# A change to a kernel

A Trainium2 kernel in Tile. Each change is traced through the code before it is run; then its result is given, and at the end why.

## The inputs

From the reference program:

~~~python
kernel_name = 'mk_decoder_preln_d4_seqx_r4_38baa7'
~~~

The reference program's inputs, by name, type and shape:

~~~text
x: float32 [16, 128, 256]
ctx_768: float32 [16, 128, 192]
L0_attn_Wq: float32 [256, 256]
L0_attn_bq: float32 [256]
L0_attn_Wk: float32 [256, 256]
L0_attn_bk: float32 [256]
L0_attn_Wv: float32 [256, 256]
L0_attn_bv: float32 [256]
L0_attn_Wo: float32 [256, 256]
L0_attn_bo: float32 [256]
L0_xattn_Wq: float32 [256, 256]
L0_xattn_bq: float32 [256]
L0_xattn_Wk: float32 [192, 256]
L0_xattn_bk: float32 [256]
L0_xattn_Wv: float32 [192, 256]
L0_xattn_bv: float32 [256]
L0_xattn_Wo: float32 [256, 256]
L0_xattn_bo: float32 [256]
L0_xattn_ln_gamma: float32 [256]
L0_xattn_ln_beta: float32 [256]
L0_ffn_Wr: float32 [256, 32]
L0_ffn_br: float32 [32]
L0_ffn_Wg_s: float32 [256, 128]
L0_ffn_bg_s: float32 [128]
L0_ffn_Wu_s: float32 [256, 128]
L0_ffn_bu_s: float32 [128]
L0_ffn_Wd_s: float32 [128, 256]
L0_ffn_bd_s: float32 [256]
L0_ffn_Wg: float32 [32, 256, 128]
L0_ffn_bg: float32 [32, 128]
L0_ffn_Wu: float32 [32, 256, 128]
L0_ffn_bu: float32 [32, 128]
L0_ffn_Wd: float32 [32, 128, 256]
L0_ffn_bd: float32 [32, 256]
L1_attn_W_q: float32 [256, 256]
L1_attn_W_k: float32 [256, 256]
L1_attn_W_v: float32 [256, 256]
L1_attn_W_o: float32 [256, 256]
L1_attn_centers: float32 [16, 64, 16]
L1_attn_log_scales: float32 [16, 64]
L1_attn_amplitudes: float32 [16, 64]
L1_xattn_Wq: float32 [256, 1024]
L1_xattn_Wk: float32 [192, 1024]
L1_xattn_Wv: float32 [192, 1024]
L1_xattn_Wo: float32 [1024, 256]
L1_xattn_bo: float32 [256]
L1_ffn_w_gate: float32 [1024, 256]
L1_ffn_w_up: float32 [1024, 256]
L1_ffn_w_down: float32 [256, 1024]
L2_attn_norm_w: float32 [256]
L2_attn_out_w_blk: float32 [256, 512]
L2_attn_out_b_blk: float32 [256]
L2_attn_f_in_w: float32 [1288, 256]
L2_attn_f_conv_w: float32 [768, 4]
L2_attn_f_conv_b: float32 [768]
L2_attn_f_dt_bias: float32 [8]
L2_attn_f_A_log: float32 [8]
L2_attn_f_D: float32 [8]
L2_attn_f_gnorm_w: float32 [512]
L2_attn_f_out_w: float32 [256, 512]
L2_attn_b_in_w: float32 [1288, 256]
L2_attn_b_conv_w: float32 [768, 4]
L2_attn_b_conv_b: float32 [768]
L2_attn_b_dt_bias: float32 [8]
L2_attn_b_A_log: float32 [8]
L2_attn_b_D: float32 [8]
L2_attn_b_gnorm_w: float32 [512]
L2_attn_b_out_w: float32 [256, 512]
L2_xattn_Wq: float32 [256, 512]
L2_xattn_Wk: float32 [192, 512]
L2_xattn_Wv: float32 [192, 512]
L2_xattn_Wout: float32 [512, 256]
L2_xattn_bout: float32 [256]
L2_ffn_Wg: float32 [256, 8]
L2_ffn_W1: float32 [8, 256, 512]
L2_ffn_W2: float32 [8, 512, 256]
L3_attn_proj_w: float32 [256, 256]
L3_attn_proj_b: float32 [256]
L3_attn_wq: float32 [16, 16, 16]
L3_attn_wk: float32 [16, 16, 16]
L3_xattn_Wq: float32 [256, 512]
L3_xattn_Wk: float32 [192, 512]
L3_xattn_Wv: float32 [192, 512]
L3_xattn_Wo: float32 [512, 256]
L3_xattn_bo: float32 [256]
L3_ffn_W_fc: float32 [1024, 256]
L3_ffn_b_fc: float32 [1024]
L3_ffn_A_fc: float32 [16, 256]
L3_ffn_B_fc: float32 [1024, 16]
L3_ffn_W_proj: float32 [256, 1024]
L3_ffn_b_proj: float32 [256]
L3_ffn_A_proj: float32 [16, 1024]
L3_ffn_B_proj: float32 [256, 16]
~~~

## The kernel

This version passes the check below. Parts that the changes do not touch are left out, as marked.

~~~python
import inspect
from contextlib import ExitStack
import concourse.bass as bass
import concourse.tile as tile
from concourse import bass_isa, mybir
from concourse.masks import make_identity
from concourse._compat import with_exitstack
F = mybir.dt.float32
BF = mybir.dt.bfloat16
U32 = mybir.dt.uint32
AF = mybir.ActivationFunctionType
ALU = mybir.AluOpType
AX = mybir.AxisListType
PSUM = bass.MemoryType.PSUM
P = 128
B = 16
T = B * P
DM = 256
DC = 192
NG = 4
GB = B // NG
GT = GB * P
# ... lines 23 to 25 left out
class Decoder:
# ... lines 27 to 31 left out
        self.wp = pool("weights", 1)
        self.hp = pool("hidden", 1)
# ... lines 34 to 46 left out
        self.ident = const.tile([P, P], F, tag="ident", name="ident")
# ... lines 48 to 52 left out
        self.eps = const.tile([P, 1], F, tag="eps", name="eps")
        nc.gpsimd.memset(self.eps, EPS)
        self.tri = {}
        for name, step, mult in (("up", 1, -1), ("low", -1, 1)):
# ... lines 57 to 70 left out
        self.bc = const.tile([P, a["bcast"].shape[1]], F, tag="bcast", name="bcast")
# ... lines 72 to 76 left out
        self.ps = self.psum.enter_context(self.tc.tile_pool(name="psum", bufs=1, space=PSUM))
    def close_psum(self):
        self.psum.close()
    def b1(self, name="b1"):
        return self.ps.tile([P, 512], F, tag="b1", name=name, bufs=4)
    def b2(self, name="b2"):
        return self.ps.tile([P, 1024], F, tag="b2", name=name, bufs=2)
    def small(self, shape, name, dt=F, bufs=None):
        return self.sm.tile(shape, dt, tag=f"{name}_{'x'.join(map(str, shape))}", name=name, bufs=bufs)
    def evac(self, out, in_):
        self.flip ^= 1
        if self.flip:
            self.nc.vector.tensor_copy(out, in_)
        else:
            self.nc.scalar.copy(out, in_)
    def slot(self, shape, name):
        return self.wp.tile(shape, F, tag="w8", name=name, bufs=7)
    def load_into(self, dst, key):
        src = self.a[key]
        rows = src.shape[0]
# ... lines 97 to 101 left out
        rows, n = self.a[key].shape
# ... lines 103 to 110 left out
    def row(self, key):
        r = self.wp.tile([1, DM], F, tag="row", name=key, bufs=6)
        self.nc.sync.dma_start(out=r, in_=self.a[key])
        return r
# ... lines 115 to 124 left out
    def mm(self, out, pairs, bias=None):
        n = len(pairs)
        for i, (lhsT, rhs) in enumerate(pairs):
            self.nc.tensor.matmul(out, lhsT, rhs, start=i == 0, stop=i == n - 1 and bias is None)
        if bias is not None:
            self.nc.tensor.matmul(out, self.ones[0:1, 0 : out.shape[0]], bias, start=False, stop=True)
# ... lines 131 to 134 left out
    def transpose_group(self, src, dst, width=DM, shift=None):
# ... lines 136 to 143 left out
    def rsqrt(self, out, in_, scale=1.0):
        self.nc.scalar.activation(out, in_, AF.Sqrt, bias=self.eps[:, 0:1], scale=scale)
        self.nc.vector.reciprocal(out, out)
    def norm_tokens(self, src, dst, engine=None):
        nc = self.nc
        st = self.small([P, GB, 6], "bnst")
        mv = self.small([P, GB, 2], "bnmv")
        rs = self.small([P, GB], "rstd")
# ... lines 152 to 159 left out
    def layernorm(self, g, engine=None):
# ... lines 161 to 164 left out
        hT = self.hp.tile([P, 2, GT], F, tag="hT", name="hT", bufs=5)
        self.transpose_group(h, hT, shift=shift)
# ... lines 167 to 178 left out
        po = self.b1("proj")[:, 0:DM]
# ... lines 180 to 190 left out
    def pinned(self, *a, **k):
        self.tc.keep_in_program_order(self.nc.tensor.matmul(*a, **k))
    def pinned_transpose(self, out, in_):
        self.tc.keep_in_program_order(self.nc.tensor.transpose(out, in_, self.ident))
    def values32(self, wk, pairs, bias, products=None):
# ... lines 196 to 199 left out
        ps = self.b1("v")[:, 0:DM]
# ... lines 201 to 209 left out
        for ps in tiles:
# ... lines 211 to 253 left out
        for i, st in enumerate(tiles):
# ... lines 255 to 267 left out
        ps = self.b1("o16")
# ... lines 269 to 281 left out
        ps = self.b1("o16t")
        for n in range(4):
            self.pinned_transpose(ps[:, n * P : (n + 1) * P], o[:, n * P : (n + 1) * P])
        po = ps.rearrange("p (h d) -> p h d", h=16)
# ... lines 286 to 292 left out
        ps = self.b1("ctr")[:, 0:DM]
# ... lines 294 to 298 left out
        ps = self.b1("proj")[:, 0:DM]
# ... lines 300 to 310 left out
        whole = not inspect.isgeneratorfunction(prologue)
# ... lines 312 to 350 left out
    def normalize(self, c, po, heads, d, eps=None):
# ... lines 352 to 421 left out
        rows, qps, norms = {}, [], {}
        def stats(gs):
            n = len(gs)
            bs = self.small([P, GB, 6], "bnst")
            mv = self.small([P, n, GB, 2], "l1mv")
            rs = self.small([P, n, GB], "l1rs")
            for i, g in enumerate(gs):
                for t in range(GB):
                    nc.vector.bn_stats(bs[:, t, :], self.x[g][:, t, :])
                    nc.vector.bn_aggr(mv[:, i, t, :], bs[:, t, :])
            self.rsqrt(rs, mv[:, :, :, 1])
            for i, g in enumerate(gs):
                rows[g] = mv[:, i], rs[:, i]
        def products(out, pairs):
            for i, (l, r) in enumerate(pairs):
                self.pinned(out, l, r, start=i == 0, stop=i == len(pairs) - 1)
# ... lines 438 to 449 left out
                sq = self.hp.tile([P, 2, GT], F, tag="hT", name="ksq", bufs=5)
                hT = self.hp.tile([P, 2, GT], F, tag="hT", name="hT", bufs=5)
# ... lines 452 to 462 left out
                def turned():
                    for k in range(2):
                        ps = self.b1("tr")
                        for t in range(GB):
                            self.pinned_transpose(ps[:, T4(t)], h[:, t, k * P : (k + 1) * P])
                        self.evac(hT[:, k, :], ps)
# ... lines 469 to 570 left out
        st = self.small([P, GB, 6], "bnst")
        mv = self.small([P, GB, 2], "bnmv")
        rs = self.small([P, GB], "rstd")
# ... lines 574 to 587 left out
        hT = self.hp.tile([P, 2, GT], F, tag="hT", name="hT", bufs=5)
# ... lines 589 to 596 left out
        E, K = 32, 8
# ... lines 598 to 670 left out
                gs = wk.tile([P, GT], F, tag="gs", name="gs", bufs=3)
# ... lines 672 to 674 left out
            def second(e, g, gs):
                pd = self.b2("down").rearrange("p (t d) -> p t d", t=GB)
                for t in range(GB):
                    self.pinned(pd[:, t, :], gs[:, t * P : (t + 1) * P], ws[e][:, 2, :], start=True, stop=True)
                if e < 0:
                    nc.vector.tensor_tensor(self.x[g], self.x[g], pd, ALU.add)
                    return
                for t in range(GB):
                    o = (g * GB + t) * E + e
                    xt = self.x[g][:, t, :]
                    nc.vector.scalar_tensor_tensor(xt, pd[:, t, :], w_all[:, o : o + 1], xt, ALU.mult, ALU.add)
# ... lines 686 to 712 left out
        S = lambda t: slice(t * P, (t + 1) * P)
        R = lambda j: slice(32 * j, 32 * j + 32)
# ... lines 715 to 734 left out
            def products(out, pairs):
                for i, (l, r) in enumerate(pairs):
                    self.pinned(out, l, r, start=i == 0, stop=i == len(pairs) - 1)
# ... lines 738 to 750 left out
                hT = self.hp.tile([P, 2, GT], F, tag="hT", name="hT", bufs=5)
# ... lines 752 to 914 left out
    def xattn64(self, H, names, bias, tag, begin=None):
# ... lines 916 to 920 left out
        R = lambda j: slice(64 * j, 64 * j + 64)
        S = lambda t: slice(t * P, (t + 1) * P)
        units = [(g, n, t) for g in range(NG) for n in range(H // 8) for t in range(GB)]
        with self.tc.tile_pool(name=tag, bufs=1) as wk:
# ... lines 925 to 930 left out
                kb = self.hp.tile([P, 4, GT], BF, tag="hT", name="kb", bufs=5)
# ... lines 932 to 977 left out
            def scores(s, t):
                st = self.b2("st64").rearrange("p (j i q) -> p j i q", j=2, i=4)
# ... lines 980 to 992 left out
            pick = wk.tile([P, 2, 32], F, tag="pick", name="pick")
# ... lines 994 to 998 left out
            nc.gpsimd.affine_select(
                out=spread.rearrange("p i j d -> p (i j) d"),
                in_=self.ones[:, 0:64].unsqueeze(1).to_broadcast([P, 8, 64]),
                pattern=[[-32, 4], [-1, 2], [0, 64]],
                compare_op=ALU.is_equal,
                fill=0.0,
                base=0,
                channel_multiplier=1,
            )
            def sums(e):
                ps = self.b1("d64")[:, 0:P]
                for j in range(2):
                    for i in range(4):
                        self.pinned(ps[32 * i : 32 * i + 32, :], pick[:, j, :], e[:, j, i, :], start=j == 0, stop=j == 1)
                r = wk.tile([P, P], F, tag="r64", name="r64", bufs=2)
                nc.vector.reciprocal(r, ps)
                return r
            def values(v, e, r):
                po, ps = self.b1("o64"), self.b1("rb64")
                for i in range(4):
                    for j in range(2):
                        self.pinned(po[R(j), S(i)], v[:, 2 * i + j, :], e[:, j, i, :], start=i == 0, stop=i == 3)
                for i in range(4):
                    self.pinned(
                        ps[:, S(i)], spread[:, i].rearrange("p j d -> p (j d)"), r, start=i == 0, stop=i == 3
                    )
                rb = wk.tile([P, 512], F, tag="rb64", name="rb64", bufs=2)
                nc.scalar.copy(rb, ps)
                cT = wk.tile([P, 512], F, tag="cT", name="cT", bufs=2)
                nc.vector.tensor_tensor(cT, po, rb, ALU.mult)
                return cT
            def project(g, n, t, cT):
                ps = self.b1("proj")[:, 0:DM]
                for i in range(4):
                    self.pinned(ps, cT[:, S(i)], wo[:, 4 * n + i, :], start=i == 0, stop=i == 3)
                self.add_x(g, t, ps)
            state = {0: prologue(0, 0)}
            nm = maxima(state[0], 0)
# ... lines 1037 to 1042 stand in the diff
                    t = units[m][2]
                    st = scores(state[m // GB], t)
                if 0 < m <= N:
                    k = m - 1
                    cTs[k] = values(state[k // GB][4][units[k][2]], es.pop(k), r)
                if m < N:
# ... lines 1049 to 1055 stand in the diff
                for work in beside.get(m, ()):
                    work()
    def l1_xattn(self):
        self.xattn64(16, [f"L1_xattn_{n}" for n in ("Wq", "Wk", "Wv", "Wo")], "L1_xattn_bo", "l1x", self.l1_ffn_begin)
    def scale8(self, src, unit, name):
        nc = self.nc
        nc.vector.tensor_reduce(unit, src, AX.X, ALU.max, apply_absolute_value=True)
        nc.vector.tensor_scalar(unit, unit, 1e-5, 1.0 / 127.0, ALU.max, ALU.mult)
        q = self.small([P, src.shape[1]], name)
        nc.vector.reciprocal(q, unit)
        return q
    def l1_ffn_begin(self):
        nc = self.nc
        ws = [self.load(f"L1_ffn_{n}") for n in ("w_gate", "w_up", "w_down")]
        flats = [w.rearrange("p c n -> p (c n)") for w in ws]
        vals = self.wp.tile([P, 12], F, tag="l1f", name="l1f")
        mean, part, wsc = vals[:, 0:3], vals[:, 3:6], vals[:, 6:9]
        both = [vals[:, 9:10], vals[:, 10:11]]
        for t, v in zip(both, (MAGIC, -MAGIC)):
            nc.gpsimd.memset(t, v)
        st = {"mean": mean, "up": both[0], "down": both[1], "sg": {}, "hT": []}
        self.l1f = st
# ... lines 1078 to 1100 left out
        hs = {}
        def stats(gs):
            n = len(gs)
            bs = self.small([P, GB, 6], "bnst")
            mv = self.small([P, n, GB, 2], "l1mv")
            rs = self.small([P, n, GB], "l1rs")
            for i, g in enumerate(gs):
                for t in range(GB):
                    nc.vector.bn_stats(bs[:, t, :], self.x[g][:, t, :])
                    nc.vector.bn_aggr(mv[:, i, t, :], bs[:, t, :])
            self.rsqrt(rs, mv[:, :, :, 1])
            for i, g in enumerate(gs):
                hs[g] = mv[:, i], rs[:, i]
        def rows(g):
            mv, rs = hs[g]
            h = self.hp.tile([P, GB, DM], F, tag="h", name="h", bufs=2)
            for t in range(GB):
                nc.vector.tensor_scalar(
                    h[:, t, :], self.x[g][:, t, :], mv[:, t, 0:1], rs[:, t : t + 1], ALU.subtract, ALU.mult
                )
            ds = self.small([P, GB], "l1ds")
            q = self.scale8(h, ds, "l1q")
            for t in range(GB):
                nc.vector.tensor_scalar(h[:, t, :], h[:, t, :], q[:, t : t + 1], MAGIC, ALU.mult, ALU.add)
            sg = self.small([P, 2, GB], "l1sg")
            for i in range(2):
                nc.vector.tensor_scalar(sg[:, i, :], ds, mean[:, i : i + 1], None, ALU.mult)
            st["sg"][g] = sg
            hs[g] = h
        def turn(g):
            if g % 2 == 0:
                st["hT"].append(self.hp.tile([P, 2, 2, GT], BF, tag="hT", name="hTb", bufs=5))
# ... lines 1133 to 1136 left out
                nc.vector.tensor_scalar(st["hT"][g // 2][:, g % 2, k, :], ps, -MAGIC, None, ALU.add)
        st["last"] = [lambda: stats([3]), lambda: rows(3), lambda: turn(3)]
        at = lambda f, *a: lambda: f(*a)
# ... lines 1140 to 1157 left out
        wg, wu, wd = f["w"]
# ... lines 1159 to 1177 left out
                nc.gpsimd.tensor_scalar(dy, dy, f["mean"][:, 2:3], None, ALU.mult)
                return dy, q
            def turned(y):
                yT = wk.tile([P, 8, P], BF, tag="yT", name="yT", bufs=3)
                for n in range(2):
                    ps = self.b1("ytr")
                    for k in range(4):
                        o = (4 * n + k) * P
                        self.pinned_transpose(ps[:, k * P : (k + 1) * P], y[:, 0, o : o + P])
                    nc.scalar.activation(
                        yT[:, 4 * n : 4 * n + 4, :].rearrange("p c n -> p (c n)"), ps, AF.Identity, bias=f["down"]
                    )
                return yT
# ... lines 1191 to 1212 left out
    def l2_attn(self):
        nc = self.nc
        CH, NH = 768, 8
# ... lines 1216 to 1224 left out
        S = lambda t: slice(t * P, (t + 1) * P)
        R = lambda j: slice(32 * j, 32 * j + 32)
        with self.tc.tile_pool(name="l2a", bufs=1) as wk:
# ... lines 1228 to 1239 left out
            each = wk.tile([P, NH], F, tag="each", name="each")
# ... lines 1241 to 1245 left out
            da = self.hp.tile([P, 2, B, 32], F, tag="hT", name="da", bufs=5)
# ... lines 1247 to 1277 left out
                hT = self.hp.tile([P, 2, GT], F, tag="hT", name="hT", bufs=5)
# ... lines 1279 to 1357 left out
            def products(u):
                ps = self.b1("cb")
                for t in range(GB):
                    self.pinned(ps[:, S(t)], u.xs[:, 4, S(t)], u.xs[:, 5, S(t)], start=True, stop=True)
                u.cb = wk.tile([P, GB, P], F, tag="cbm", name="cbm", bufs=2)
                copy(u.cb.rearrange("p t n -> p (t n)"), ps)
# ... lines 1364 to 1434 left out
            def project(u, t):
                ps = self.b1("proj")[:, 0:DM]
                for c in range(4):
                    self.pinned(ps, u.z[:, c, S(t)], pw[:, u.i, c, :], start=c == 0, stop=c == 3)
                return ps
# ... lines 1440 to 1507 left out
            last, ys = None, None
            for m in range(M):
                after = Unit(m + 1) if m + 1 < M else None
                ws = decays(u, 0)
# ... lines 1512 to 1514 left out
                xt = by_token(u, 0)
# ... lines 1516 to 1521 left out
                po = []
                if last:
                    mean = length(last)
# ... lines 1525 to 1527 left out
                    po = [project(last, t) for t in range(2)]
# ... lines 1529 to 1533 left out
                ys = outputs(u, 0, ws, xd)
# ... lines 1535 to 1542 left out
                ws = decays(u, 1)
                xt = by_token(u, 1)
# ... lines 1545 to 1548 left out
                if after:
                    next(cs)
                    channel(after, 1)
                    gate(after, 0)
                    silu(after, 4)
                    channel(after, 2)
                    gate(after, 1)
# ... lines 1556 to 1558 left out
                    gate(after, 2)
                    silu(after, 1)
                    silu(after, 2)
                    gate(after, 3)
                    silu(after, 3)
                ys = outputs(u, 1, ws, xd)
                last, u = u, after
            gated(last, 1, ys)
            squares(last, 1)
            po = [project(last, t) for t in range(2)]
            mean = length(last)
            next(mean)
            next(mean)
            for t in range(GB):
                add(last, t, po[t] if t < 2 else project(last, t))
    def l2_xattn(self):
        self.xattn64(8, [f"L2_xattn_{n}" for n in ("Wq", "Wk", "Wv", "Wout")], "L2_xattn_bout", "l2x", self.l2_ffn_begin)
# ... lines 1576 to 1656 stand in the diff
            number = tile_([1, NB], "number", I32)
            nc.gpsimd.iota(number, pattern=[[1, NB]], base=0, channel_multiplier=0)
            numberf = tile_([1, NB], "numberf")
            nc.gpsimd.tensor_copy(numberf, number)
            run = [tile_([P, 8 + B, E], f"run{i}", BF) for i in range(2)]
            for r in run:
                nc.gpsimd.memset(r[:, 0:8, :], 0.0)
# ... lines 1664 to 1739 stand in the diff
            nc.vector.scalar_tensor_tensor(flat(score), flat(sel), -1.0, flat(score), ALU.add, ALU.add)
            nc.vector.tensor_reduce(m, score, AX.X, ALU.max)
            nc.vector.tensor_scalar(m, m, 0.0, 2.0, ALU.is_ge, ALU.mult)
            nc.vector.tensor_tensor(other, p3, bcast(m), ALU.subtract)
            nc.vector.tensor_tensor(score, score, other, ALU.max)
            gate = tile_([P, B], "gate")
            nc.vector.tensor_reduce(gate, score, AX.X, ALU.max)
            nc.vector.tensor_tensor(score, score, bcast(gate), ALU.is_equal)
            nc.vector.tensor_tensor(score, score, over_t(eight), ALU.mult)
# ... lines 1749 to 1755 stand in the diff
            nc.vector.tensor_scalar(nb, nb, -MAGIC, None, ALU.add)
            own = self.small([P, E], "own8")
            nc.vector.tensor_copy(own, nb)
            for i, k in enumerate((1, 2, 4)):
                src, dst = ends[i % 2], ends[1 - i % 2]
                nc.vector.tensor_tensor(dst[:, 4:], src[:, 4:], src[:, 4 - k : 4 + E - k], ALU.add)
            end = ends[1][:, 4:]
# ... lines 1763 to 1773 stand in the diff
                end[0:1, :].unsqueeze(1).to_broadcast([1, NB, E]),
                numberf.unsqueeze(2).to_broadcast([1, NB, E]),
                ALU.is_le,
            )
            eb = tile_([1, NB], "eb")
            nc.vector.tensor_reduce(eb, done, AX.X, ALU.add)
# ... lines 1780 to 1812 stand in the diff
                    self.pinned_transpose(ps[:, k * P : (k + 1) * P], hbs[-(-b // 4)][:, (b - 1) % 4 if b else 0, k * P : (k + 1) * P])
                hTs[b] = wk.tile([P, 2, P], F, tag="hTs", name="hTs", bufs=3)
                nc.vector.tensor_copy(hTs[b].rearrange("p c n -> p (c n)"), ps)
            def first_product(b):
                ps = self.b1("h1")
                hT = hTs.pop(b)
                for k in range(2):
                    self.pinned(ps, hT[:, k, :], ws[b][0][:, k, :], start=k == 0, stop=k == 1)
                y = wk.tile([P, 512], F, tag="y", name="y", bufs=2)
                nc.scalar.activation(y, ps, AF.Gelu)
                return y
            def turn(b, y):
                ps = self.b1("ytr")
                for c in range(4):
                    self.pinned_transpose(ps[:, c * P : (c + 1) * P], y[:, c * P : (c + 1) * P])
                yTs[b] = wk.tile([P, 4, P], F, tag="yT", name="yT", bufs=2)
                nc.vector.tensor_copy(yTs[b].rearrange("p c n -> p (c n)"), ps)
            def second_product(b):
                po = self.b1("h2")[:, 0:DM]
                yT = yTs.pop(b)
                for c in range(4):
# ... lines 1834 to 1840 stand in the diff
                if b + 1 < NB:
                    fetch(b + 1)
                y = first_product(b)
                if b + 1 < NB:
                    tokens(b + 1)
                if b:
# ... lines 1847 to 1859 stand in the diff
        G = lambda g: slice(g * GT, (g + 1) * GT)
        orders = []
        for j in range(4):
            q, k = [0, 0, 0, 1, 1, 1, 2], [0, 1, 2, 0, 1, 2, 0]
# ... lines 1864 to 1868 left out
        wqk = self.slot([P, 2, 2, P], "wqk")
        for i, n in enumerate(("L3_wq_heads", "L3_wk_heads")):
            self.load_into(wqk[:, i], n)
        pT = [self.slot([P, T], "pT") for _ in range(2)]
        es = [self.slot([P, 4, GT], "e") for _ in range(3)]
        parts = self.tc.dram_tile([3, 2, 2 * P, T], BF, name="parts")
        row1 = self.tc.dram_tile([64, P], BF, name="row1")
        shifts = [self.tc.dram_tile([8, P], BF, name=f"shifts{i}") for i in range(4)]
        def pinned(*a, **k):
            self.tc.keep_in_program_order(nc.tensor.matmul(*a, **k))
        def turned(*a):
            self.tc.keep_in_program_order(nc.tensor.transpose(*a))
        def moved(queue, **k):
            self.tc.keep_in_program_order(queue.dma_start(**k))
        with self.tc.tile_pool(name="l3a", bufs=1) as wk:
# ... lines 1884 to 1889 left out
            onesb = wk.tile([64, P], BF, tag="onesb", name="onesb")
# ... lines 1891 to 1911 left out
                ss = [self.hp.tile([P, 2, 2, GT], BF, tag="hT", name="parts", bufs=5) for _ in range(2)]
# ... lines 1913 to 1928 left out
            hTs = {}
            def transposed(g):
                h = self.layernorm(g)
                hT = self.hp.tile([P, 2, GT], F, tag="hT", name="hT", bufs=5)
# ... lines 1933 to 1939 left out
            def project(g):
                ps = two("pT")
                hT = hTs.pop(g)
                for half in range(2):
                    for k in range(2):
                        pinned(ps[:, half, :], pw[:, k, half * P : (half + 1) * P], hT[:, k, :], start=k == 0, stop=k == 1)
                    nc.scalar.activation(
                        pT[half][:, G(g)], ps[:, half, :], AF.Identity, bias=self.c("L3_proj_b")[:, half : half + 1]
                    )
                    yield
# ... lines 1950 to 2141 left out
        ws = [self.load("L3_W_fcT"), self.load("L3_W_projT")]
# ... lines 2143 to 2219 left out
    bcast = {
        "ln_gamma": i["L0_xattn_ln_gamma"],
        "ln_beta": i["L0_xattn_ln_beta"],
        "L0_br": i["L0_ffn_br"],
        "L2_dt_bias": both("dt_bias"),
        "L2_A_log": both("A_log"),
    }
    for table, parts, axis in ((COLS, cols, 1), (BCAST, bcast, 0)):
# ... lines 2228 to 2245 left out
    turned = lambda v: np.swapaxes(v.reshape(2, 4, 2, -1), 1, 2)
# ... lines 2247 to 2290 left out
~~~

## The check

Each version is built for the chip and then run in the instruction-level simulator with its race detector on. The run must end, and the outputs must be finite and agree with the reference within bounds. A version can fail by a data race, a semaphore race, a deadlock, NaN or inf, wrong values, a read of memory that it has not written, or a refusal by the build. The simulator fills memory that was never written with NaN and refuses most reads of bytes that still belong to an earlier tile. Tile gives a tile its slot at its first write; tiles of one tag take their slots in the order in which the code first writes them, while other ready work may be reordered; a deadlock over slots is found when the kernel is built.

## Change 1, to the kernel above

~~~diff
--- before.py
+++ after.py
@@ -1037,6 +1037,8 @@
             N = len(units)
             es, cTs = {}, {}
             for m in range(N + 2):
+                if m == N:
+                    project(*units[m - 2], cTs.pop(m - 2))
                 if 0 < m <= N:
                     r = sums(es[m - 1])
                 if m < N:
@@ -1049,7 +1051,7 @@
                     es[m] = exponentials(st, nm)
                     if m + 1 < N:
                         nm = maxima(state[(m + 1) // GB], units[m + 1][2])
-                if m > 1:
+                if m > 1 and m != N:
                     project(*units[m - 2], cTs.pop(m - 2))
                 if m < N and t == GB - 2 and m + 2 < N:
                     state[(m + 2) // GB] = prologue(*units[m + 2][:2])
@@ -1576,81 +1578,126 @@
     def l2_ffn_begin(self):
         nc = self.nc
         E = 8
-        wg = self.wp.tile([P, 2, 32], F, tag="wg2", name="wg2")
-        nc.gpsimd.memset(wg, 0.0)
-        nc.sync.dma_start(out=wg[:, :, 0:E], in_=self.a["L2_ffn_Wg"].rearrange("(c p) n -> p c n", p=P))
-        zero = self.hp.tile([P, DM], F, tag="hT", name="zero", bufs=5)
-        nc.gpsimd.memset(zero, 0.0)
-        NB = B + E - 1
-        hs = self.tc.dram_tile([NB * P, DM], F, name="hs")
+        I32 = mybir.dt.int32
+        wg = self.wp.tile([P, 2, E], F, tag="wg2", name="wg2")
+        nc.sync.dma_start(out=wg, in_=self.a["L2_ffn_Wg"].rearrange("(c p) n -> p c n", p=P))
+        W = DM + 1
+        NB = B - 2 + E - 1
+        zero = self.hp.tile([P, DM + NB], F, tag="hT", name="zero", bufs=5)
+        nc.gpsimd.memset(zero[:, 0:DM], 0.0)
+        nc.gpsimd.iota(zero[:, DM:].bitcast(I32), pattern=[[P, NB]], base=T, channel_multiplier=1)
+        hs = self.tc.dram_tile([NB * P, W], F, name="hs")
         for b in range(NB):
-            nc.sync.dma_start(out=hs[b * P : (b + 1) * P, :], in_=zero)
-        h = [self.slot([P, 8, DM], "hall") for _ in range(2)]
-        st = {"hs": hs, "h": h}
+            nc.sync.dma_start(out=hs[b * P : (b + 1) * P, 0:DM], in_=zero[:, 0:DM])
+        nc.sync.dma_start(out=hs[:, DM:W].rearrange("(b p) o -> p (b o)", p=P), in_=zero[:, DM:])
+        h = [self.slot([P, 7, W], "hall") for _ in range(2)]
+        for i in range(2):
+            nc.gpsimd.iota(h[i][:, :, DM:W].bitcast(I32), pattern=[[P, 7], [0, 1]], base=(2 + 7 * i) * P, channel_multiplier=1)
+        st = {"hs": hs, "h": h, "NB": NB}
         self.l2f = st
-        vals = {}
-        def stats(gs):
-            n = len(gs)
+        vals, logit = {}, {}
+        def tables():
+            pr = self.hp.tile([P, 1024], F, tag="h", name="pr", bufs=2)
+            p3, same = pr[:, 0:128], pr[:, 128:256]
+            bits, own = pr[:, 256:336].bitcast(I32), pr[:, 336:346].bitcast(I32)
+            pick, j8, mine, e8 = pr[:, 352:360], pr[:, 360:368], pr[:, 368:376], pr[:, 376:384]
+            j8i = pr[:, 384:392].bitcast(I32)
+            nc.gpsimd.iota(j8i, pattern=[[1, 8]], base=0, channel_multiplier=0)
+            nc.gpsimd.tensor_copy(j8, j8i)
+            nc.vector.tensor_reduce(pick, self.ident.rearrange("p (q j) -> p j q", j=8), AX.X, ALU.add)
+            nc.vector.tensor_reduce(e8, self.ident.rearrange("p (e q) -> p e q", e=E), AX.X, ALU.add)
+            nc.gpsimd.tensor_copy(same.rearrange("p (e q) -> p e q", e=E), e8.unsqueeze(2).to_broadcast([P, E, 16]))
+            nc.vector.tensor_tensor(mine, pick, j8, ALU.mult)
+            nc.vector.tensor_reduce(mine[:, 0:1], mine, AX.X, ALU.add)
+            for i in range(10):
+                nc.vector.tensor_scalar(bits[:, 8 * i : 8 * i + 8], j8, float(1 << (3 * i)), None, ALU.mult)
+                nc.vector.tensor_scalar(own[:, i : i + 1], mine[:, 0:1], float(1 << (3 * i)), None, ALU.mult)
+            st.update(p3=p3.rearrange("p (t e) -> p t e", e=E), same=same, bits=bits, own=own, pick=pick)
+        def stats(ts):
+            n = len(ts)
             bs = self.small([P, GB, 6], "bnst")
-            mv = self.small([P, n, GB, 2], "l1mv")
-            rs = self.small([P, n, GB], "l1rs")
-            for i, g in enumerate(gs):
-                for t in range(GB):
-                    nc.vector.bn_stats(bs[:, t, :], self.x[g][:, t, :])
-                    nc.vector.bn_aggr(mv[:, i, t, :], bs[:, t, :])
-            self.rsqrt(rs, mv[:, :, :, 1])
-            for i, g in enumerate(gs):
-                vals[g] = mv[:, i], rs[:, i]
-        def rows(g):
-            mv, rs = vals[g]
-            for t in range(GB):
-                nc.vector.tensor_scalar(
-                    h[g // 2][:, g % 2 * GB + t, :], self.x[g][:, t, :], mv[:, t, 0:1], rs[:, t : t + 1], ALU.subtract, ALU.mult
-                )
-        def logits(g):
-            hT = self.hp.tile([P, 2, GT], F, tag="hT", name="hT", bufs=5)
-            for k in range(2):
-                ps = self.b1("tr")
-                for t in range(GB):
-                    self.pinned_transpose(ps[:, t * P : (t + 1) * P], h[g // 2][:, g % 2 * GB + t, k * P : (k + 1) * P])
-                self.evac(hT[:, k, :], ps)
-            r = slice(32 * g, 32 * g + 32)
-            ps = self.b1("lT")
-            for k in range(2):
-                self.pinned(ps[r, :], wg[:, k, :], hT[:, k, :], start=k == 0, stop=k == 1)
-            if g == 0:
-                st["lT"] = self.hp.tile([P, GT], F, tag="h", name="lT", bufs=2)
-            nc.scalar.copy(st["lT"][r, :], ps[r, :])
-        st["last"] = [lambda: stats([3]), lambda: rows(3), lambda: logits(3)]
+            mv = self.small([P, 8, 2], "l1mv")[:, 0:n]
+            rs = self.small([P, 8], "l1rs")[:, 0:n]
+            for i, t in enumerate(ts):
+                nc.vector.bn_stats(bs[:, i % GB, :], self.x[t // GB][:, t % GB, :])
+                nc.vector.bn_aggr(mv[:, i, :], bs[:, i % GB, :])
+            self.rsqrt(rs, mv[:, :, 1])
+            for i, t in enumerate(ts):
+                vals[t] = mv[:, i, 0:1], rs[:, i : i + 1]
+        def row(t):
+            return h[(t - 2) // 7][:, (t - 2) % 7, 0:DM] if t > 1 else st["first"][:, t, :]
+        def rows(ts):
+            if ts[0] == 0:
+                st["first"] = self.hp.tile([P, 2, DM], F, tag="hT", name="hfirst", bufs=5)
+            for t in ts:
+                mean, root = vals[t]
+                nc.vector.tensor_scalar(row(t), self.x[t // GB][:, t % GB, :], mean, root, ALU.subtract, ALU.mult)
+        def logits(ts):
+            n = len(ts)
+            S = lambda i: slice(i * P, (i + 1) * P)
+            if ts[0] == 0:
+                hT = self.hp.tile([P, 2, GT], F, tag="h", name="hTd", bufs=2)
+                st["hT"] = hT
+            else:
+                hT = self.hp.tile([P, 2, n * P], F, tag="hT", name="hT", bufs=5)
+            if n > 2:
+                for k in range(2):
+                    ps = self.b1("tr")[:, 0 : n * P]
+                    for i, t in enumerate(ts):
+                        self.pinned_transpose(ps[:, S(i)], row(t)[:, S(k)])
+                    self.evac(hT[:, k, :], ps)
+            else:
+                ps = self.b1("tr")[:, 0 : 2 * n * P]
+                for k in range(2):
+                    for i, t in enumerate(ts):
+                        self.pinned_transpose(ps[:, S(k * n + i)], row(t)[:, S(k)])
+                nc.vector.tensor_copy(hT.rearrange("p k n -> p (k n)"), ps)
+            ps = self.b1("logits")[:, 0 : n * E]
+            for i in range(n):
+                for k in range(2):
+                    self.pinned(ps[:, i * E : (i + 1) * E], hT[:, k, S(i)], wg[:, k, :], start=k == 0, stop=k == 1)
+            p = st["p3"][:, ts[0] : ts[-1] + 1, :]
+            l3 = ps.rearrange("p (t e) -> p t e", e=E)
+            m = self.small([P, B], "m16")[:, 0:n]
+            nc.vector.tensor_reduce(m, l3, AX.X, ALU.max)
+            nc.vector.tensor_tensor(p, l3, m.unsqueeze(2).to_broadcast([P, n, E]), ALU.subtract)
+        def softmax(g):
+            p = st["p3"][:, g * GB : (g + 1) * GB, :]
+            pf = p.rearrange("p t e -> p (t e)")
+            nc.scalar.activation(pf, pf, AF.Exp)
+            m = self.small([P, B], "m16")[:, 0:GB]
+            nc.vector.tensor_reduce(m, p, AX.X, ALU.add)
+            nc.vector.reciprocal(m, m)
+            nc.vector.tensor_tensor(p, p, m.unsqueeze(2).to_broadcast([P, GB, E]), ALU.mult)
+        def table():
+            self.tc.keep_in_program_order(nc.scalar.activation(self.small([P, 1], "dy"), self.eps, AF.Exp))
+        G = lambda *gs: [t for g in gs for t in range(g * GB, (g + 1) * GB)]
+        st["last"] = [lambda: stats([15]), table, lambda: rows([15]), lambda: logits([15]), lambda: softmax(3)]
         at = lambda f, *a: lambda: f(*a)
         return {
-            10: [at(stats, [0, 1]), at(rows, 0)],
-            11: [at(rows, 1), at(logits, 0)],
-            12: [at(logits, 1)],
-            14: [at(stats, [2]), at(rows, 2)],
-            15: [at(logits, 2)],
+            10: [tables, at(stats, G(0, 1)), at(rows, G(0))],
+            11: [at(rows, G(1)), at(logits, G(0))],
+            12: [at(logits, G(1)), at(softmax, 0)],
+            13: [at(stats, G(2)), at(softmax, 1), at(rows, G(2))],
+            14: [at(logits, G(2))],
+            15: [at(softmax, 2)],
+            16: [at(stats, [12, 13, 14]), at(rows, [12, 13, 14]), at(logits, [12, 13, 14])],
         }
     def l2_ffn(self):
         nc = self.nc
         E, CAP = 8, T // 8
-        NB = B + E - 1
+        f = self.l2f
+        NB, W = f["NB"], DM + 1
         I32 = mybir.dt.int32
-        hs = self.l2f["hs"]
-        ys = self.tc.dram_tile([NB * P, DM], F, name="ys")
+        hs = f["hs"]
+        ys = self.tc.dram_tile([T + NB * P, DM], F, name="ys")
+        S = lambda t: slice(t * P, (t + 1) * P)
         with self.tc.tile_pool(name="l2f", bufs=1) as wk:
             tile_ = lambda shape, name, dt=F, bufs=1: wk.tile(shape, dt, tag=name, name=name, bufs=bufs)
             onesb = tile_([P, P], "onesb", BF)
             nc.gpsimd.memset(onesb, 1.0)
             upb = tile_([P, P], "upb", BF)
             nc.gpsimd.tensor_copy(upb, self.tri["up"])
-            bits = tile_([P, 15, 3], "bits", I32)
-            for i in range(15):
-                for j in range(3):
-                    nc.gpsimd.memset(bits[:, i, j : j + 1], (j + 1) << (2 * i))
-            m8 = tile_([P, E], "m8")
-            nc.vector.tensor_reduce(m8, self.ident.rearrange("p (t e) -> p e t", e=E), AX.X, ALU.add)
-            same = tile_([P, B, E], "same")
-            nc.gpsimd.tensor_copy(same, m8.unsqueeze(1).to_broadcast([P, B, E]))
             eight = tile_([P, E], "eight")
             for n in range(E):
                 nc.gpsimd.memset(eight[:, n : n + 1], float(E - n))
@@ -1664,76 +1711,131 @@
             ends = [tile_([P, 4 + E], f"ends{i}") for i in range(2)]
             for r in ends:
                 nc.gpsimd.memset(r[:, 0:4], 0.0)
-            for work in self.l2f["last"]:
+            def weights(e):
+                w = self.slot([P, 2, 1024], "W12")
+                w1 = w[:, 0, :].rearrange("p (c f) -> p c f", c=2)
+                w2 = w[:, 1, :].rearrange("p (c d) -> p c d", c=4)
+                for dst, name in ((w1, "W1"), (w2, "W2")):
+                    a = self.a[f"L2_ffn_{name}"]
+                    src = a[e : e + 1] if isinstance(e, int) else a[bass.ds(e, 1)]
+                    nc.sync.dma_start(out=dst, in_=src.rearrange("o (c p) f -> p (o c) f", p=P))
+                return w1, w2
+            yd = tile_([P, E, 2 * DM], "yd")
+            def dense():
+                hT = f["hT"]
+                def second(e, w2, yT):
+                    po = self.b1("yd")
+                    for t in range(2):
+                        for c in range(4):
+                            self.pinned(
+                                po[:, t * DM : (t + 1) * DM], yT[:, c, S(t)], w2[:, c, :], start=c == 0, stop=c == 3
+                            )
+                            if c % 2:
+                                if t and c == 3:
+                                    nc.scalar.copy(yd[:, e, :], po)
+                                yield
+                last = None
+                for e in range(E):
+                    w1, w2 = weights(e)
+                    ps = self.b2("h1d").rearrange("p (c n) -> p c n", c=4)
+                    for c in range(4):
+                        for k in range(2):
+                            self.pinned(ps[:, c, :], w1[:, k, S(c)], hT[:, k, 0 : 2 * P], start=k == 0, stop=k == 1)
+                        if c < 3:
+                            yield
+                    yT = tile_([P, 4, 2 * P], "yTd", bufs=2)
+                    nc.scalar.activation(yT, ps, AF.Gelu)
+                    yield
+                    if last:
+                        yield from second(*last)
+                    last = e, w2, yT
+                yield from second(*last)
+            pieces = dense()
+            def fill(n):
+                for _ in range(n):
+                    next(pieces, None)
+            def products(out, pairs):
+                for i, (l, r) in enumerate(pairs):
+                    self.pinned(out, l, r, start=i == 0, stop=i == len(pairs) - 1)
+            p3 = f["p3"]
+            flat = lambda a: a.rearrange("p t e -> p (t e)")
+            bcast = lambda a: a.unsqueeze(2).to_broadcast([P, B, E])
+            over_t = lambda a, n=B: a.unsqueeze(1).to_broadcast([P, n, E])
+            pT = tile_([P, 8 * P], "pT")
+            copies = tile_([P, 8, E, 2, 8], "copies")
+            def copied(g):
+                i = g % 2 * GB
+                nc.vector.tensor_copy(
+                    copies[:, i : i + GB, :, g // 2, :],
+                    p3[:, g * GB : (g + 1) * GB, :].unsqueeze(3).to_broadcast([P, GB, E, 8]),
+                )
+            def turned(k):
+                ps = self.b1("pT")
+                for i in range(4):
+                    self.pinned_transpose(ps[:, S(i)], copies[:, 4 * k + i].rearrange("p e c j -> p (e c j)"))
+                nc.vector.tensor_copy(pT[:, k * 512 : (k + 1) * 512], ps)
+            for work in f["last"]:
                 work()
-            h = self.l2f["h"]
-            early = self.small([P, 1], "dy")
-            nc.scalar.activation(early, self.eps, AF.Exp)
-            lT = self.l2f["lT"]
-            ps = self.b1("logits")
-            for t in range(GB):
-                self.pinned_transpose(ps[:, t * P : (t + 1) * P], lT[:, t * P : (t + 1) * P])
-            p3 = tile_([P, B, E], "p3")
-            flat = lambda a: a.rearrange("p t e -> p (t e)")
-            by_group = lambda a: a.rearrange("p (g t) e -> p g t e", g=NG)
-            m = self.small([P, B], "m16")
-            l3 = ps.rearrange("p (t g n) -> p g t n", t=GB, g=NG)[:, :, :, 0:E]
-            m4 = m.rearrange("p (g t) -> p g t", g=NG)
-            nc.vector.tensor_reduce(m4, l3, AX.X, ALU.max)
-            bcast = lambda a: a.unsqueeze(2).to_broadcast([P, B, E])
-            over_t = lambda a: a.unsqueeze(1).to_broadcast([P, B, E])
-            nc.vector.tensor_tensor(by_group(p3), l3, m4.unsqueeze(3).to_broadcast([P, NG, GB, E]), ALU.subtract)
-            nc.scalar.activation(flat(p3), flat(p3), AF.Exp)
-            nc.vector.tensor_reduce(m, p3, AX.X, ALU.add)
-            nc.vector.reciprocal(m, m)
-            nc.vector.tensor_tensor(p3, p3, bcast(m), ALU.mult)
-            ps = self.b1("pT")[:, 0:P]
-            self.pinned_transpose(ps, flat(p3))
-            pT = tile_([P, P], "pT")
-            nc.vector.tensor_copy(pT, ps)
-            best = tile_([P, 4], "best")
-            nc.vector.memset(best, 0.0)
-            thr = best[:, 3:4]
-            cand = tile_([P, 3], "cand", I32)
-            mask = tile_([P, P], "mask", BF)
-            count = tile_([P, 3], "count")
-            for i in range(14, -1, -1):
-                nc.vector.tensor_tensor(cand, bits[:, i], thr.bitcast(I32).to_broadcast([P, 3]), ALU.bitwise_or)
-                for j in range(3):
-                    nc.vector.tensor_scalar(
-                        mask, pT, cand.bitcast(F)[:, j : j + 1], 0.0, ALU.is_ge, ALU.add, accum_out=count[:, j : j + 1]
-                    )
-                ps = self.b1("count")[:, 0:3]
-                self.pinned(ps, flat(same), count, start=True, stop=True)
-                nc.vector.scalar_tensor_tensor(best[:, 0:3], ps, CAP - 0.5, cand.bitcast(F), ALU.is_ge, ALU.mult)
+            for g in (0, 2, 1):
+                copied(g)
+            turned(0)
+            copied(3)
+            fill(3)
+            turned(1)
+            thr = tile_([P, 1], "thr")
+            best = tile_([P, 8], "best")
+            cand = tile_([P, 9], "cand", I32)
+            mask = tile_([P, 8 * P], "mask", BF)
+            count = tile_([P, 1], "count")
+            counts = tile_([P, 8], "counts")
+            for i in range(9, -1, -1):
+                b8 = slice(8 * i, 8 * i + 8)
+                if i == 9:
+                    own, all8 = f["own"][:, i : i + 1], f["bits"][:, b8]
+                else:
+                    own, all8 = cand[:, 8:9], cand[:, 0:8]
+                    nc.vector.tensor_tensor(own, f["own"][:, i : i + 1], thr.bitcast(I32), ALU.bitwise_or)
+                nc.vector.tensor_scalar(mask, pT, own.bitcast(F), 0.0, ALU.is_ge, ALU.add, accum_out=count)
+                nc.vector.tensor_scalar(counts, f["pick"], count, None, ALU.mult)
+                if i < 9:
+                    nc.vector.tensor_tensor(all8, f["bits"][:, b8], thr.bitcast(I32).to_broadcast([P, 8]), ALU.bitwise_or)
+                ps = self.b1("count")[:, 0:8]
+                products(ps, [(f["same"], counts)])
+                fill(2)
+                nc.vector.scalar_tensor_tensor(best, ps, CAP - 0.5, all8.bitcast(F), ALU.is_ge, ALU.mult)
                 nc.vector.tensor_reduce(thr, best, AX.X, ALU.max)
             ps = self.b1("thr")[:, 0:P]
             self.pinned_transpose(ps, thr.to_broadcast([P, P]))
-            thrf = ps.rearrange("p (t e) -> p t e", e=E)
-            def ranks(mask):
-                nc.vector.tensor_copy(run[0][:, 8:, :], mask)
+            fill(1)
+            thrf = over_t(ps.rearrange("p (e q) -> p e q", e=E)[:, :, 0])
+            def ranks(mask, n):
+                end = 8 + n
+                nc.vector.tensor_copy(run[0][:, 8:end, :], mask)
                 for i, k in enumerate((1, 2, 4, 8)):
                     src, dst = run[i % 2], run[1 - i % 2]
-                    nc.vector.tensor_tensor(dst[:, 8:, :], src[:, 8:, :], src[:, 8 - k : 8 + B - k, :], ALU.add)
+                    nc.vector.tensor_tensor(dst[:, 8:end, :], src[:, 8:end, :], src[:, 8 - k : end - k, :], ALU.add)
                 ps = self.b1("rank")
-                self.mm(ps[:, 0 : B * E], [(upb, flat(mask)), (onesb, flat(run[0][:, 7 : 7 + B, :]))])
-                self.mm(ps[:, B * E : (B + 1) * E], [(onesb, run[0][:, 7 + B, :])])
-                return ps[:, 0 : B * E].rearrange("p (t e) -> p t e", e=E), ps[:, B * E : (B + 1) * E]
+                fill(1)
+                products(ps[:, 0 : n * E], [(upb, flat(mask)), (onesb, flat(run[0][:, 7 : end - 1, :]))])
+                products(ps[:, n * E : (n + 1) * E], [(onesb, run[0][:, end - 1, :])])
+                return ps[:, 0 : n * E].rearrange("p (t e) -> p t e", e=E), ps[:, n * E : (n + 1) * E]
             above = tile_([P, B, E], "above", BF)
             equal = tile_([P, B, E], "equal", BF)
             nc.vector.tensor_tensor(above, p3, thrf, ALU.is_gt)
             nc.vector.tensor_tensor(equal, p3, thrf, ALU.is_equal)
             ps = self.b1("above")[:, 0 : B * E]
-            self.mm(ps, [(onesb, flat(above))])
+            products(ps, [(onesb, flat(above))])
             n = self.small([P, E], "rest8")
             nc.vector.tensor_reduce(n, ps.rearrange("p (t e) -> p e t", e=E), AX.X, ALU.add)
             rest = self.small([P, E], "rest8")
             nc.vector.tensor_scalar(rest, n, -1.0, float(CAP), ALU.mult, ALU.add)
-            rank, _ = ranks(equal)
+            rank, _ = ranks(equal, B)
+            fill(4)
             sel = tile_([P, B, E], "sel")
             nc.vector.tensor_tensor(sel, rank, over_t(rest), ALU.is_le)
             nc.vector.tensor_tensor(sel, sel, equal, ALU.mult)
             nc.vector.tensor_tensor(sel, sel, above, ALU.add)
+            m = self.small([P, B], "m16")
             score = tile_([P, B, E], "score")
             other = tile_([P, B, E], "other")
             nc.vector.tensor_tensor(score, p3, sel, ALU.mult)
@@ -1749,7 +1851,8 @@
             nc.vector.tensor_reduce(m, score, AX.X, ALU.max)
             oh = tile_([P, B, E], "oh", BF)
             nc.vector.tensor_tensor(oh, score, bcast(m), ALU.is_equal)
-            rank, n = ranks(oh)
+            D = B - 2
+            rank, n = ranks(oh[:, 2:, :], D)
             nb = ends[0][:, 4:]
             nc.vector.tensor_scalar(nb, n, 1.0 / P, 0.5 - 1.0 / 256, ALU.mult, ALU.add)
             nc.vector.tensor_scalar(nb, nb, MAGIC, None, ALU.add)
@@ -1763,11 +1866,12 @@
             first = self.small([P, E], "first8")
             nc.vector.tensor_tensor(first, end, own, ALU.subtract)
             nc.vector.tensor_scalar(first, first, float(P), -1.0, ALU.mult, ALU.add)
-            nc.vector.tensor_tensor(other, rank, over_t(first), ALU.add)
-            nc.vector.tensor_tensor(other, other, oh, ALU.mult)
-            nc.vector.tensor_reduce(m, other, AX.X, ALU.add)
+            o14 = other[:, 2:, :]
+            nc.vector.tensor_tensor(o14, rank, over_t(first, D), ALU.add)
+            nc.vector.tensor_tensor(o14, o14, oh[:, 2:, :], ALU.mult)
+            nc.vector.tensor_reduce(m[:, 2:], o14, AX.X, ALU.add)
             at = tile_([P, B], "at", U32)
-            nc.vector.tensor_copy(at, m)
+            nc.vector.tensor_copy(at[:, 2:], m[:, 2:])
             done = tile_([1, NB, E], "done")
             nc.vector.tensor_tensor(
                 done,
@@ -1780,33 +1884,40 @@
             nc.vector.tensor_scalar(eb, eb, float(E - 1), None, ALU.min)
             ebi = tile_([1, NB], "ebi", I32)
             nc.vector.tensor_copy(ebi, eb)
-            moves = []
-            for t in range(B):
-                i = nc.gpsimd.indirect_dma_start(
-                    hs[:, :], bass.IndirectOffsetOnAxis(ap=at[:, t : t + 1], axis=0), h[t // 8][:, t % 8, :], None
-                )
+            def each(moves, i):
                 for j in moves:
                     self.tc.declare_no_dep(i.ins, j.ins, reason="the rows of different tokens are different")
                 moves.append(i)
-            hbs, hTs, ws, yTs = {}, {}, {}, {}
+            moves = []
+            for t in range(2, B):
+                i = nc.gpsimd.indirect_dma_start(
+                    hs[:, :],
+                    bass.IndirectOffsetOnAxis(ap=at[:, t : t + 1], axis=0),
+                    f["h"][(t - 2) // 7][:, (t - 2) % 7, :],
+                    None,
+                )
+                each(moves, i)
+            fill(64)
+            w2 = tile_([P, 2, E], "w2")
+            self.tc.keep_in_program_order(
+                nc.vector.tensor_tensor(w2, oh[:, 0:2, :], gate[:, 0:2].unsqueeze(2).to_broadcast([P, 2, E]), ALU.mult)
+            )
+            for e in range(E):
+                for t in range(2):
+                    xt = self.x[0][:, t, :]
+                    nc.vector.scalar_tensor_tensor(
+                        xt, yd[:, e, t * DM : (t + 1) * DM], w2[:, t, e : e + 1], xt, ALU.mult, ALU.add
+                    )
+            hbs, hTs, ws, yTs, backs = {}, {}, {}, {}, []
             def fetch(b):
                 if b == 0 or b % 4 == 1:
                     k = min(4, NB - b) if b else 1
-                    hbs[-(-b // 4)] = wk.tile([P, 4, DM], F, tag="hb", name="hb", bufs=3)
+                    hbs[-(-b // 4)] = wk.tile([P, 4, W], F, tag="hb", name="hb", bufs=3)
                     nc.scalar.dma_start(
                         out=hbs[-(-b // 4)][:, 0:k, :], in_=hs[b * P : (b + k) * P, :].rearrange("(b p) d -> p b d", p=P)
                     )
                 e = nc.sync.value_load(ebi[0:1, b : b + 1], min_val=0, max_val=E - 1)
-                w = self.slot([P, 2, 1024], "W12")
-                w1 = w[:, 0, :].rearrange("p (c f) -> p c f", c=2)
-                w2 = w[:, 1, :].rearrange("p (c d) -> p c d", c=4)
-                nc.sync.dma_start(
-                    out=w1, in_=self.a["L2_ffn_W1"][bass.ds(e, 1)].rearrange("o (c p) f -> p (o c) f", p=P)
-                )
-                nc.sync.dma_start(
-                    out=w2, in_=self.a["L2_ffn_W2"][bass.ds(e, 1)].rearrange("o (c p) d -> p (o c) d", p=P)
-                )
-                ws[b] = w1, w2
+                ws[b] = weights(e)
             def tokens(b):
                 ps = self.b1("htr")[:, 0:DM]
                 for k in range(2):
@@ -1834,7 +1945,9 @@
                     self.pinned(po, yT[:, c, :], ws[b][1][:, c, :], start=c == 0, stop=c == 3)
                 yo = wk.tile([P, DM], F, tag="yo", name="yo", bufs=2)
                 nc.scalar.copy(yo, po)
-                nc.scalar.dma_start(out=ys[b * P : (b + 1) * P, :], in_=yo)
+                ids = hbs[-(-b // 4)][:, (b - 1) % 4 if b else 0, DM:W].bitcast(U32)
+                i = nc.gpsimd.indirect_dma_start(ys[:, :], bass.IndirectOffsetOnAxis(ap=ids, axis=0), yo, None)
+                each(backs, i)
             fetch(0)
             tokens(0)
             for b in range(NB):
@@ -1847,13 +1960,17 @@
                     second_product(b - 1)
                 turn(b, y)
             second_product(NB - 1)
-            for t in range(B):
-                back = wk.tile([P, DM], F, tag="back", name="back", bufs=4)
-                nc.gpsimd.indirect_dma_start(
-                    back, None, ys[:, :], bass.IndirectOffsetOnAxis(ap=at[:, t : t + 1], axis=0)
+            for g in range(NG):
+                t0 = 0 if g else 2
+                back = wk.tile([P, GB, W], F, tag="hb", name="back", bufs=3)[:, :, 0:DM]
+                nc.sync.dma_start(
+                    out=back[:, t0:, :],
+                    in_=ys[(g * GB + t0) * P : (g + 1) * GT, :].rearrange("(t p) d -> p t d", p=P),
                 )
-                xt = self.x[t // GB][:, t % GB, :]
-                nc.vector.scalar_tensor_tensor(xt, back, gate[:, t : t + 1], xt, ALU.mult, ALU.add)
+                for t in range(t0, GB):
+                    xt = self.x[g][:, t, :]
+                    n = g * GB + t
+                    nc.vector.scalar_tensor_tensor(xt, back[:, t, :], gate[:, n : n + 1], xt, ALU.mult, ALU.add)
     def l3_attn(self):
         nc = self.nc
         r = lambda j: slice(32 * j, 32 * j + 32)
~~~

### Trace

1. Hunks in order.
- `xattn64` loop: `project` of unit N-2 moves to the top of trip `m == N` (tag `b1`, `cTs`, `x`).
- `l2_ffn_begin`: `wg` [P,2,8]; NB 23 to 21; `zero` and `hs` gain an id column (W=257); `hall` becomes [P,7,257] in `w8`, with an iota; new `pr` and `hTd` (tag `h`), `hfirst` (tag `hT`); per-tile `stats`, `rows`, `logits`, `softmax`; new schedule.
- `l2_ffn` head: `ys` has T+NB·P rows; old tables are removed.
- `dense` generator (`w8`, `b1`, `b2`, `yd`, `yTd`), `copies`, `pT`, base-8 threshold search, `ranks(mask, n)`.
- Routing restricted to tiles 2..15.
- Scatter into `hs`, dense add for tiles 0 and 1, `hb` width W.
- Indirect scatter into `ys`; plain read-back under tag `hb`.

2. Is `x` final when `stats` reads it? With H=8, N=16 and trip m projects unit m-2 before the `beside` work. Units 0..7 finish at m=9 and are read at 10. Unit 11 finishes at 13 and `stats(G(2))` follows in that trip. Unit 14 is projected at the top of m=16 from `cTs[14]`, made at m=15. Tile 15 is projected at m=17 and handled in `last`. The guard `m != N` prevents a second pop.

3. Do the long-lived tiles exhaust a tag? Tag `h` (2 slots) holds `pr` from m=10 and `hTd` from m=11, 4096 bytes each. Prologues run at m=2, 6, 10, the last one ahead of `tables` in the same trip, and no printed line of `l2_ffn` takes `h`. `pr` is last read as `p3`, `hTd` in `dense`. Tag `hT` carries `hfirst` over m=10..11, then one logits tile at a time. The two `hall` tiles (7196 bytes) now take `w8` slots at the iota. The call site of `begin` and the weight loads are left out; four weights plus two is 6 of 7. In `dense`, two `W12` tiles live beside the two `hall`. No cycle appears.

4. Who writes what is read from `pr`? `j8i` by iota, `j8` by the copy, and `pick`, `e8`, `mine`, `same`, `bits`, `own` all in `tables`. `p3` tiles 0..14 come from `logits` at m=11, 12, 14, 16 and tile 15 from `last`, before `softmax(3)`. `hTd` gets both k at 512 columns. For n=3 the shapes are 384 against 384; for n=1, 256 against 256. GpSimd touches SBUF only.

5. The id column. `zero[:, DM:]` holds 2048+128b+p. The DMA target `hs[:, DM:W].rearrange("(b p) o -> p (b o)")` has a last step of 128·257 elements. The Trainium skill, "DMA: Bandwidth & Descriptors", states that a non-contiguous last dimension lowers to one descriptor per element. That gives 2688 elements, 168 per engine over 16 engines, far under the 65,535 limit. Each element is named once, and column 256 is disjoint from the zero fills of columns 0..255. Whether the builder adds a check of its own on such a pattern, the Trainium skill does not say. The `hall` ids are (2+7i+k)·128+p, which matches `row(t)` at `h[(t-2)//7][:, (t-2)%7]`: t=2 gives 256+p, t=15 gives 1920+p.

6. Threshold search. `copied(g)` places tile 4g+t at slot (g%2)·4+t, half c=g//2. After the transpose, partition 16e+8c+j holds 1024 tokens of expert e. `turned(0)` needs g=0 and 2, `turned(1)` needs g=1 and 3, and each is copied first. Partition p tests digit p%8. `counts = pick·count` and `same` sum the 16 partitions of the expert, so column j counts all 2048 tokens. Digit 0 equals the current `thr`, whose count already reaches 256, so the maximum never falls. At i=9 `thr` is written before any read. Values j·2^27 are exact in fp32, and 30 bits cover 0x3F800000 with no NaN pattern. `thrf` takes column 16e of the transposed `thr`. Each VectorE instruction has one PSUM input.

7. PSUM accumulation under `fill`. The Trainium skill, "PSUM — Partial Sum Buffer", states that a first matmul clears the written-bits of its bank on the quadrants it writes, not the data, so two open groups in one bank and quadrant collide. In `yd`, t=0 runs c=0..3 before t=1 starts. In `h1d`, each c closes k=0,1 before the next c. In `logits`, each i closes before the next. The matmuls that fall between yields write other tiles, hence other banks, and all are pinned. `ranks` closes its `n * E`-column group before the 8-column one starts.

8. `b1` pressure and generator count. Pieces number 4 for e=0, 8 for each of e=1..7 and 4 for the tail, 64 in all. Earlier fills use 3+20+1+1+4+1=30, so `fill(64)` drains the other 34, and `yd[:, 7]` is copied before the dense add. At most one routing tile (`count`, `thr`, `above`, `rank`) overlaps its neighbour, plus two `yd` tiles, which fits four slots. `h1d` is freed by its Gelu, and `yTd` with 2 slots holds e and e-1.

9. Routing bounds. 14·128 tokens over 8 experts need at most 14+7=21 blocks, equal to NB. `ranks(oh[:, 2:], 14)` reads rows below 22 only, with rows 0..7 zeroed. `at[:, 0:2]` is never written and never read, since the loop starts at t=2.

10. `ys`. Each routed token has one `oh` entry, so rows 256..2047 are each written once. Padding rows go to unique rows 2048..4735, inside T+NB·P=4736. Indices are therefore unique within and across the scatters, which supports `declare_no_dep`. That call links only the writers among themselves, so each read-back still follows them, and it reads rows from (g·4+t0)·128 only, skipping rows 0..255. `back[:, 0:2]` of g=0 is not read.

11. Tag `hb` (3 slots): index 0 serves b=0, 1 serves b=1..4, up to 5 for b=17..20, with k=4 ending at row 2688=NB·P. `fetch(5)` opens index 2 while index 1 stays live to `second_product(4)` and index 0 is free, so two are live. The four `back` tiles rotate as each add finishes. Tiles 0 and 1 receive the sum over e of `yd·oh·gate`, the chosen expert times its gate, which equals the routed form.

12. Space: `l2f` grows by about 30 KiB (`yd` 16, `yTd` 8, `pT` 3.5, `copies` 4, `mask` 2, less `back` 4). The other pools are left out and the total cannot be formed.

13. Weighing: no race, stale read, slot cycle or wrong index follows from the printed lines. The remaining exposure is a refusal at build, from the per-element id DMA or from space. The riskiest new access is the scatter into `ys` through `ids`, closed by `iota(zero[:, DM:].bitcast(I32), pattern=[[P, NB]], base=T, ...)`, which gives every padding row its own in-range target. The version is expected to pass.

Verdict before the run: it passes the check (chance of passing: 57 in 100).

### Result

The version passed the check. It also gave the right result on a Trainium2 chip.

## Why change 1 passed

A near version failed with a data race:

~~~text
RaceCondition: Single-core race (core 0)
WRITE(ys_15723) without proper synchronization with prior op WRITE(ys_15723) that updates DMASW6_49 to 64, but this WRITE only waited on DMASW6_49 >= 48. Both are SDMA packets (numbered per (queue, engine) ring, over the whole run, in the order their producers registered them): prior is packet #30 on SWDGE queue 0 (qPoolDynamic) engine 8; current is packet #31 on SWDGE queue 0 (qPoolDynamic) engine 8: same ring (engine 8), but no packet from #30 up to (not including) #31 carries DMB or WB, and a bit on the later packet itself orders nothing before it. Remedy: DMB or WB on the earlier packet (o [cut]
[cut]
~~~

From that version to this one:

~~~diff
--- before.py
+++ after.py
@@ -1583,11 +1583,12 @@
         nc.sync.dma_start(out=wg, in_=self.a["L2_ffn_Wg"].rearrange("(c p) n -> p c n", p=P))
         W = DM + 1
-        zero = self.hp.tile([P, W], F, tag="hT", name="zero", bufs=5)
-        nc.gpsimd.memset(zero, 0.0)
-        nc.gpsimd.iota(zero[:, DM:W].bitcast(I32), pattern=[[1, 1]], base=T, channel_multiplier=1)
         NB = B - 2 + E - 1
+        zero = self.hp.tile([P, DM + NB], F, tag="hT", name="zero", bufs=5)
+        nc.gpsimd.memset(zero[:, 0:DM], 0.0)
+        nc.gpsimd.iota(zero[:, DM:].bitcast(I32), pattern=[[P, NB]], base=T, channel_multiplier=1)
         hs = self.tc.dram_tile([NB * P, W], F, name="hs")
         for b in range(NB):
-            nc.sync.dma_start(out=hs[b * P : (b + 1) * P, :], in_=zero)
+            nc.sync.dma_start(out=hs[b * P : (b + 1) * P, 0:DM], in_=zero[:, 0:DM])
+        nc.sync.dma_start(out=hs[:, DM:W].rearrange("(b p) o -> p (b o)", p=P), in_=zero[:, DM:])
         h = [self.slot([P, 7, W], "hall") for _ in range(2)]
         for i in range(2):
@@ -1690,5 +1691,5 @@
         I32 = mybir.dt.int32
         hs = f["hs"]
-        ys = self.tc.dram_tile([T + P, DM], F, name="ys")
+        ys = self.tc.dram_tile([T + NB * P, DM], F, name="ys")
         S = lambda t: slice(t * P, (t + 1) * P)
         with self.tc.tile_pool(name="l2f", bufs=1) as wk:
@@ -1899,5 +1900,7 @@
             fill(64)
             w2 = tile_([P, 2, E], "w2")
-            nc.vector.tensor_tensor(w2, oh[:, 0:2, :], gate[:, 0:2].unsqueeze(2).to_broadcast([P, 2, E]), ALU.mult)
+            self.tc.keep_in_program_order(
+                nc.vector.tensor_tensor(w2, oh[:, 0:2, :], gate[:, 0:2].unsqueeze(2).to_broadcast([P, 2, E]), ALU.mult)
+            )
             for e in range(E):
                 for t in range(2):
~~~

The weak place is the indirect scatter of `yo` into `ys`. `each(backs, i)` calls `declare_no_dep` between all 21 scatters, so any two of them that no other wait orders are safe only if they do not name the same row. Of the 2688 rows of `hs`, 1792 carry token ids 256..2047 and 896 are padding. The line that keeps them apart is `iota(zero[:, DM:].bitcast(I32), pattern=[[P, NB]], base=T, channel_multiplier=1)`. It gives the padding row at block b, partition p the id 2048+128b+p, at most 4735, inside `[T + NB * P, DM]`.

The near version used `pattern=[[1, 1]], base=T` and copied one `zero` into every block, with `ys` of `T + P` rows. Its 896 padding rows shared 128 targets, so different scatters wrote the same row. The message shows this: two `WRITE(ys_15723)`, packets #30 and #31 on one ring, the later having waited only for `DMASW6_49 >= 48` while the earlier raises it to 64. The scatters are the only printed writers of `ys`, and the ids within one block differ in both versions, so these are two of the scatters; the message names no block. The last hunk, `keep_in_program_order` on `w2`, changes no index into `ys`.

The rule: writes of two DMAs to the same bytes need a completion wait, and a shared queue or engine does not order them. It comes from the message and agrees with the Trainium skill, "DMA: Bandwidth & Descriptors". The read-back takes rows below 2048 only; no run of the near version on a chip is shown.

The trace in hindsight. Step 10 decided it: padding ids 2048..4735 are unique and in range, which makes `declare_no_dep` true among the scatters into `ys`. Step 13 named the same `iota` as the closing line, and the near version failed exactly there.

Step 1 is false in "`zero` and `hs` gain an id column (W=257)": only `hs` is 257 wide, while `zero` is `DM + NB` = 277 wide, with 21 id columns. Step 5 used the right layout. Step 1 also lists `softmax` as per-tile, but `softmax(g)` takes a group of `GB` tiles.

Step 3 rested on left-out lines for "four weights plus two is 6 of 7", and step 12 could not form a space total. The result shows that the slots and the space suffice, though not the count itself, and it settles the doubt of step 5: the build accepts the per-element id DMA.

To carry over. Where indirect scatters into one DRAM tile are declared independent with `declare_no_dep`, check that every destination index, padding rows included, is unique across all of the scatters and lies inside the tile.
